# A change to a kernel

A Trainium2 kernel in raw Bass. Each change is traced through the code before it is run; then its result is given, and at the end why.

## The inputs

From the reference program:

~~~python
kernel_name = 'mk_decoder_preln_d1_seqx_r2_2d5325'
~~~

The reference program's inputs, by name, type and shape:

~~~text
x: float32 [4, 2048, 512]
ctx_1024: float32 [4, 128, 512]
mask_BxS2_bf1: bool [4, 128]
L0_attn_qkv_w: float32 [1536, 512]
L0_attn_qkv_b: float32 [1536]
L0_attn_out_w: float32 [512, 512]
L0_attn_out_b: float32 [512]
L0_xattn_Wq: float32 [512, 512]
L0_xattn_bq: float32 [512]
L0_xattn_Wk: float32 [512, 512]
L0_xattn_bk: float32 [512]
L0_xattn_Wv: float32 [512, 512]
L0_xattn_bv: float32 [512]
L0_xattn_Wo: float32 [512, 512]
L0_xattn_bo: float32 [512]
L0_ffn_Win: float32 [512, 64]
L0_ffn_bin_: float32 [64]
L0_ffn_W1: float32 [64, 16]
L0_ffn_b1: float32 [64, 16]
L0_ffn_W2: float32 [64, 16]
L0_ffn_b2: float32 [64]
L0_ffn_Wout: float32 [64, 512]
L0_ffn_bout: float32 [512]
~~~

## The kernel

This version passes the check below. Parts that the changes do not touch are left out, as marked.

~~~python
from contextlib import ExitStack
import numpy as np
import concourse.bass as bass
from concourse import mybir
F32 = mybir.dt.float32
F32R = mybir.dt.float32r
F16 = mybir.dt.float16
U8 = mybir.dt.uint8
ALU = mybir.AluOpType
ACT = mybir.ActivationFunctionType
AX = mybir.AxisListType
P = 128
D = 512
DK = D // P
R = 4
S = 2048
H = 16
DH = D // H
C = 128
TILES = S // P
SCALE = DH ** -0.5
EPS = 1e-5
# ... lines 23 to 30 left out
def wait(eng, sem, count):
    if isinstance(count, int) and count <= 0:
        return
    eng.wait_ge(sem, count)
def wait_each(eng, *pairs):
    pairs = [(sem, count if isinstance(count, int) else eng.snap(count)) for sem, count in pairs]
    for sem, count in pairs:
# ... lines 38 to 40 left out
def run_steps(eng, step, last):
    for j in (-1, 0, 1, 2):
        step(j, j % 2)
    with eng.Fori(0, (TILES - 4) // 2) as i:
        step(2 * i + 3, 1)
        step(2 * i + 4, 0)
    for j in range(TILES - 1, last + 1):
        step(j, j % 2)
def run_self_steps(eng, step):
    for j in (-1, 0, 1, 2):
        step(j, j % 2)
# ... lines 52 to 58 stand in the diff
def has(j, shift=0):
# ... lines 60 to 66 stand in the diff
        def sem(name):
            return stack.enter_context(nc.semaphore(name))
        ident, wqkv, bout = keep["ident"], keep["wqkv"], keep["bout"]
        with ExitStack() as early:
            def sb0(name, shape, dt=F32):
                return early.enter_context(nc.sbuf_tensor(name, shape, dt))
            wk = [sb0(f"wk{h}", [P, DK, D], F32R) for h in range(2)]
            ctxT = [sb0(f"ctxT{h}", [P, DK, R * C], F32R) for h in range(2)]
            ctx = sb0("ctx", [P, R, D])
            vT = sb0("vT", [P, DK, R * C])
            with ExitStack() as later:
# ... lines 78 to 80 left out
            raw2 = sb0("raw2", [P, DK, D])
            mask = sb0("mask", [P, R * C])
            maskfill = sb0("maskfill", [P, R * C], F32R)
            raw1 = sb0("raw1", [P, DK, D])
# ... lines 85 to 87 left out
        xres = [sb(f"xres{p}", [P, R, D]) for p in range(2)]
# ... lines 89 to 92 left out
        x = [keep["x_tile"], sb("x_tile1", [P, R, D])]
        prod_pool = sb("prod_pool", [P, 2, D])
        wout = [None, sb("wout1", [P, DK, D], F32R)]
# ... lines 96 to 102 stand in the diff
        w_first = sb("w_first", [P, 3, D])
        wv = xT[1]
        khi = ctxT[1]
# ... lines 106 to 109 left out
        stats = sb("stats", [P, R, 6])
        mv = sb("mv", [P, R, 2])
        vare = sb("vare", [P, R])
        rstd = sb("rstd", [P, R])
        nmr = sb("nmr", [P, R])
        half = sb("half", [P, R])
# ... lines 116 to 118 left out
        x_in_sem = [keep["x_in"], sem("x_in1")]
        x1_out = [sem(f"x1_out{p}") for p in range(2)]
        consts, fill_set = sem("consts"), sem("fill_set")
        bn_done, mv_done, var_done, rstd_done, nmr_done, xn_done = (
            sem("bn_done"), sem("mv_done"), sem("var_done"), sem("rstd_done"), sem("nmr_done"), sem("xn_done"))
        res_done = sem("res_done")
# ... lines 125 to 132 left out
        out_psum, x1_done = sem("out_psum"), sem("x1_done")
# ... lines 134 to 141 left out
        mask_f, mask_inv, fill_ready, mask_rows = sem("mask_f"), sem("mask_inv"), sem("fill_ready"), sem("mask_rows")
        k_out, v_out, m_out = sem("k_out"), sem("v_out"), sem("m_out")
        shift_ready, w_fixed, xn_raw = sem("shift_ready"), sem("w_fixed"), sem("xn_raw")
        vscale = keep["vscale"]
        k_dram, v_dram = scratch["k"], scratch["v"]
        def chunk(c):
            cols = slice(c * D, (c + 1) * D)
            return w_in["wqkv"][:, cols], wqkv[0][:, :, cols], wqkv[1][:, :, cols]
        first = [(w_in["wv"], wv[0][:, :, :], wv[1][:, :, :]), (w_in["wk"], wk[0][:, :, :], wk[1][:, :, :]),
                 chunk(0), chunk(1), chunk(2), (w_in["wout"], wout[0][:, :, :], wout[1][:, :, :])]
# ... lines 152 to 157 stand in the diff
        blocks = "(k p) n -> p k n"
        stage_win, stage_wf = xn[:, :, 0:2 * M], xn[:, :, 2 * M:2 * M + P]
        pieces = [([(qk[:, 0, :, :], w_in["wq"].rearrange(blocks, p=P))], keep["wq"], qk[:, 0, :, :]),
                  ([(qk[:, 1, :, :], w_in["wo"].rearrange(blocks, p=P))], keep["wo"], qk[:, 1, :, :]),
                  ([(stage_win[:, :, M * z:M * z + M], w_in["win"].rearrange(blocks, p=P)) for z in range(2)],
                   keep["win"], stage_win),
                  ([(stage_wf[M * z:M * z + M, :, :], w_in["wf"].rearrange("m (k n) -> m k n", k=DK))
                    for z in range(2)], keep["wf"], stage_wf)]
        def wait_x(eng, j, p, shift):
            q = (p + shift) % 2
            count = 16 * ((j + shift) // 2 + 1) if isinstance(j, int) else 8 * (j + shift - q) + 16
# ... lines 169 to 171 left out
        def _(sp):
            def rows(j):
                return bass.ds(j * P, P) if isinstance(j, int) else bass.ds(sp.snap(j * P), P)
            def load_piece(n):
                wait(sp, p_lo, FREED[n])
                sp.dma_start(raw[SLOT[n]][:, :, :],
                             first[n][0].rearrange("(k p) n -> p k n", p=P)).then_inc(in_raw[SLOT[n]], 16)
            def store_ctx():
                sp.wait_ge(mask_rows, 1)
                sp.dma_start(scratch["mask"].rearrange("r p c -> p r c"),
                             maskfill[:, :].rearrange("p (r c) -> p r c", c=C).bitcast(F32)).then_inc(m_out, 16)
                sp.wait_ge(k_lo, DK)
                for r in range(R):
                    cols = slice(r * C, (r + 1) * C)
                    sp.dma_start(k_dram[r, :, 0, :, :], khi[:, :, cols].bitcast(F32)).then_inc(k_out, 16)
                    sp.dma_start(k_dram[r, :, 1, :, :], klo[:, :, cols].bitcast(F32)).then_inc(k_out, 16)
                sp.wait_ge(v_l, R)
                for r in range(R):
                    for a in range(2):
                        sp.dma_start(v_dram[r, :, a, :], vparts[:, r, a, :]).then_inc(v_out, 16)
            sp.dma_start(ctx[:, :, :], ctx_in.rearrange("b c d -> c b d")).then_inc(in_ctx, 16)
            load_piece(0)
            sp.dma_start(x[0][:, :, :], x_in[:, 0:P, :].rearrange("t p d -> p t d")).then_inc(x_in_sem[0], 16)
# ... lines 195 to 198 left out
            def step(j, p):
                if is_step(j, -1):
                    sp.wait_ge(p_lo, 3)
# ... lines 202 to 204 left out
                if has(j, 2):
                    at = rows(j + 2)
                    wait_each(sp, (xn_done, R * (j + 1)), (res_done, j + 1))
                    sp.dma_start(x[p][:, :, :],
                                 x_in[:, at, :].rearrange("t p d -> p t d")).then_inc(x_in_sem[p], 16)
                if is_step(j, TILES):
                    sp.wait_ge(qk_sum, R * TILES)
                    sp.wait_ge(xt_psum, R * TILES)
                    for n, (loads, _, _) in enumerate(pieces):
                        for dst, part in loads:
                            sp.dma_start(dst, part).then_inc(in_w[n], 16)
# ... lines 216 to 231 stand in the diff
                base = 8 * a + 4 * (t - 2)
                wait(pool, prob_done, a + 1)
                wait(pool, qkv_sb, N_QKV * (a + 1))
                wait(pool, at_psum, R * (a - 1) + t + 1)
                for s in (0, 2):
# ... lines 237 to 244 left out
                    nc.gpsimd.tensor_tensor(dst, prod_pool[:, 0, :], prod_pool[:, 1, :],
                                            ALU.add).then_inc(pool_step, 1)
                pool.wait_ge(pool_step, base + 4)
                nc.gpsimd.tensor_tensor(attn[:, t, :], attn[:, t, :], prod_pool[:, 0, :],
                                        ALU.add).then_inc(attn_pool, 1)
                pool.wait_ge(attn_pool, 2 * a + t - 1)
            def step(j, p):
                if has(j, 1):
                    wait(pool, var_done, j + 2)
                    wait(pool, xn_done, R * (j + 1))
                    nc.gpsimd.tensor_tensor(rstd[:, :], vare[:, :], half[:, :], ALU.pow).then_inc(rstd_done, 1)
# ... lines 256 to 261 left out
                    pool.wait_ge(m_out, 16)
                    pool.wait_ge(k_out, 16 * 2 * R)
# ... lines 264 to 270 stand in the diff
                        wait(pool, x1_out[p], 8 * (j - p))
                    wait_x(pool, j, p, 0)
                    for t in range(R):
                        last = nc.gpsimd.tensor_tensor(xres[p][:, t, :], x[p][:, t, :], bout[:, :], ALU.add)
                    last.then_inc(res_done, 1)
            def shift_weights(c):
# ... lines 277 to 279 left out
                nc.gpsimd.tensor_tensor(raw[SLOT[n]][:, :, :], raw[SLOT[n]][:, :, :],
                                        shift[:, c:c + 1, :].to_broadcast([P, DK, D]), ALU.add).then_inc(w_fixed, 1)
# ... lines 282 to 285 left out
            nc.gpsimd.memset(half[:, :], -0.5).then_inc(consts, 1)
# ... lines 287 to 289 left out
        def _(pe):
# ... lines 291 to 314 left out
            def step(j, p):
                def turn_free(n):
                    kind, t = TB_TURNS[n - 2] if n >= 2 else TB_TURNS[n + 6]
                    at = j if n >= 2 else j - 1
                    if kind == "a":
                        wait(pe, at_lo, R * (at - 1) + t + 1) if has(at, -1) else None
                    else:
                        wait(pe, xt_lo, R * (at + 1) + t + 1) if has(at, 1) and not is_step(at, -2) else None
# ... lines 323 to 333 left out
                def xn_T(t):
                    if not has(j, 1):
                        return
                    wait(pe, xn_done, R * (j + 1) + t + 1)
# ... lines 338 to 341 left out
                    transpose_row(n % 2, xn, t).then_inc(xt_psum, 1)
# ... lines 343 to 423 left out
        def _(act):
            def step(j, p):
                def a_hi(t):
# ... lines 427 to 431 left out
                    nc.scalar.activation(aT[t % 2][0][:, :, :].rearrange("p k n -> p (k n)"),
                                         tb[TB_TURNS.index(("a", t)) % 2][:, :], ACT.Copy).then_inc(at_hi, 1)
                def x_hi(t):
# ... lines 435 to 441 left out
                    nc.scalar.activation(xT[1 - p][0][:, :, tok], bank, ACT.Copy).then_inc(xt_hi, 1)
                def take(g):
# ... lines 444 to 453 left out
                    nc.scalar.activation(dst, qb[g % 4][:, :], ACT.Copy,
                                         scale=SCALE if c == 0 else 1.0).then_inc(qkv_sb, 1)
                def first_hi(n):
# ... lines 457 to 459 left out
                    nc.scalar.activation(first[n][1], raw[SLOT[n]][:, :, :], ACT.Copy).then_inc(p_hi, 1)
                def split_hi(n):
# ... lines 462 to 465 left out
                    act.wait_ge(qkv_psum, N_QKV * TILES)
                    for k in range(DK):
                        if n == 1:
                            last = nc.scalar.activation(whi[:, k, :], staging[:, k, :], ACT.Copy,
                                                        scale=keep["vscale"][:, k:k + 1])
                        elif k == 0:
                            last = nc.scalar.activation(whi, staging, ACT.Copy)
                    last.then_inc(w_hi, 1)
                if is_step(j, -1):
                    for k in range(DK):
                        act.wait_ge(trans, k + 1)
# ... lines 477 to 483 stand in the diff
                    wait(act, rstd_done, j + 2)
                    wait_x(act, j, p, 1)
                    wait(act, xt_psum, R * (j + 1))
                    for t in range(R):
                        last = nc.scalar.activation(xn[:, t, :], x[1 - p][:, t, :], ACT.Identity, bias=nmr[:, t:t + 1],
                                                    scale=rstd[:, t:t + 1])
                    last.then_inc(xn_raw, 1)
# ... lines 491 to 497 stand in the diff
                        if m == 2:
                            first_hi(2)
                        act.wait_ge(v_prod, m + 1)
                        nc.scalar.activation(vT[:, m, :], qb[m][:, :], ACT.Identity, bias=bkv[:, 1, m:m + 1]
                                             ).then_inc(v_sb, 1)
                if is_step(j, 0):
                    for m in range(DK):
                        act.wait_ge(k_masked, m + 1)
                        nc.scalar.activation(khi[:, m, :], kT[:, m, :], ACT.Copy).then_inc(k_hi, 1)
                split_hi(0)
                split_hi(1)
# ... lines 509 to 514 stand in the diff
                        act.wait_ge(v_trans, r + 1)
                        nc.scalar.activation(vparts[:, r, 0, :], (tb + ob)[r][:, :], ACT.Copy).then_inc(v_h, 1)
                if is_step(j, 0):
# ... lines 518 to 531 left out
            for i, name in enumerate(("bk", "bv")):
                act.dma_start(bkv[:, i, :], b_in[name]).then_inc(in_bkv, 16)
            act.dma_start(shift[:, :, :].rearrange("p c n -> p (c n)"),
                          b_in["bqkv"].rearrange("(o n) -> o n", o=1).to_broadcast([P, 3 * D])).then_inc(in_bias, 16)
            act.dma_start(w_first[:, :, :].rearrange("p c n -> p (c n)"),
                          w_in["wqkv"][0:1, :].to_broadcast([P, 3 * D])).then_inc(in_bias, 16)
# ... lines 538 to 541 left out
        def _(dve):
            def step(j, p):
                a = j - 1
                def score_mul(t):
# ... lines 546 to 551 left out
                    nc.vector.tensor_tensor(prod[:, 0:n, :], qk[:, 1, 0:n, :],
                                            qk[:, 0, t:t + 1, :].to_broadcast([P, n, D]), ALU.mult).then_inc(qk_mul, 1)
                def score_sum(t):
# ... lines 555 to 558 left out
                    nc.vector.tensor_reduce(logit[:, t, 0:n, :].rearrange("p s h -> p (s h)"),
                                            prod[:, 0:n, :].rearrange("p s (h d) -> p (s h) d", d=DH),
                                            AX.X, ALU.add).then_inc(qk_sum, 1)
                def stats_of(n, ahead):
# ... lines 563 to 565 left out
                    last.then_inc(bn_done, 1)
                    wait(dve, bn_done, n + 1)
                def variance_of(n):
                    for t in range(R):
                        last = nc.vector.bn_aggr(mv[:, t, :], stats[:, t, :])
                    last.then_inc(mv_done, 1)
                    wait(dve, mv_done, n + 1)
                    wait(dve, rstd_done, n)
                    nc.vector.tensor_scalar(vare[:, :], mv[:, :, 1], EPS, None, ALU.add).then_inc(var_done, 1)
                def shift_mean():
                    if not has(j, 1):
                        return
                    wait(dve, rstd_done, j + 2)
                    wait(dve, xn_done, R * (j + 1))
# ... lines 580 to 751 left out
            def keys():
                dve.wait_ge(in_bkv, 32)
                for m in range(DK):
                    dve.wait_ge(k_prod, m + 1)
                    nc.vector.scalar_tensor_tensor(out=kT[:, m, :], in0=qb[m][:, :], scalar=bkv[:, 0, m:m + 1], in1=mask[:, :],
                                                   op0=ALU.add, op1=ALU.mult).then_inc(k_masked, 1)
            def keys_lo():
                for m in range(DK):
                    dve.wait_ge(k_hi, m + 1)
                    nc.vector.tensor_tensor(klo[:, m, :], kT[:, m, :], khi[:, m, :].bitcast(F32),
                                            ALU.subtract).then_inc(k_lo, 1)
            def values():
                for r in range(R):
                    dve.wait_ge(v_h, r + 1)
                    nc.vector.tensor_tensor(vparts[:, r, 1, :], (tb + ob)[r][:, :], vparts[:, r, 0, :], ALU.subtract).then_inc(v_l, 1)
# ... lines 767 to 790 left out
TURNS = [turn for t in range(R) for turn in slot_turns(t)]
# ... lines 792 to 803 left out
def active(j, kind, i):
    shift = {"pv": -(i == 0), "aT": -(i == 0), "wo": -(i < 2), "x2T": -(i < 3), "pT": 0,
             "xT": 1, "q": 1, "s": -1, "out": -2}[kind]
    return has(j, shift)
# ... lines 808 to 813 left out
def bank_before(j, turn):
    at = TURNS.index(turn) - 4
    while True:
        step, place = (j, at) if at >= 0 else (j - 1, at + len(TURNS))
        if isinstance(step, int) and step < -1:
            return None
        kind, i = TURNS[place]
        if active(step, kind, i):
            return kind, TURNS_OVER[kind](step, i)
# ... lines 823 to 829 stand in the diff
        def sem(name):
            return stack.enter_context(nc.semaphore(name))
        ident, vscale = keep["ident"], keep["vscale"]
        wq, wo, win, wf = keep["wq"], keep["wo"], keep["win"], keep["wf"]
# ... lines 834 to 838 left out
        b2 = sb("b2", [P, 1])
        ones = sb("ones", [P, P], F32R)
# ... lines 841 to 847 stand in the diff
        xT = [sb(f"xT_c{h}", [P, DK, 4 * P], F32R) for h in range(2)]
        q = [sb(f"q{h}", [P, DK, 4 * P], F32R) for h in range(2)]
# ... lines 850 to 854 left out
        x2T = [sb(f"x2T{h}", [P, DK, 4 * P], F32R) for h in range(2)]
# ... lines 856 to 858 left out
        gT = [sb(f"gT{h}", [P, 4 * P], F32R) for h in range(2)]
        ntop = sb("ntop", [P, H])
# ... lines 861 to 868 stand in the diff
        ring = [stack.enter_context(nc.psum_tensor(f"ring{i}", [P, 512], F32)) for i in range(4)]
        psum = {k: sem(f"psum_{k}") for k in TURNS_OVER}
        taken = {k: sem(f"taken_{k}") for k in TURNS_OVER}
        hi = {k: sem(f"hi_{k}") for k in ("xT", "x2T", "aT", "pT", "q")}
        in_small = sem("in_small")
# ... lines 874 to 881 stand in the diff
        relu_done, hinged, g_hi, g_lo = sem("relu_done"), sem("hinged"), sem("g_hi"), sem("g_lo")
        stored = [[sem(f"stored{p}_{t}") for t in range(R)] for p in range(2)]
        small = [(bo[:, :], b_in["bo"].rearrange("(o n) -> o n", o=1).to_broadcast([P, D])),
                 (bf[:, :], b_in["bf"].rearrange("(o n) -> o n", o=1).to_broadcast([P, D])),
                 (bq[:, :], b_in["bq"]), (bin_[0:M, :], b_in["bin"]), (bin_[M:2 * M, :], b_in["bin"]),
                 (b2[0:M, :], b_in["b2"])]
        small += [(hinge[M * z:M * z + M, n, :], b_in[name][z]) for n, name in enumerate(("w1", "b1", "w2"))
                  for z in range(2)]
        block = stack.enter_context(nc.Block())
        @block.sync
        def _(sp):
            def load_ctx(j, p):
                row = j // 4
                rows = [row * P]
                rows = rows if isinstance(j, int) else [sp.snap(first) for first in rows]
                wait_each(sp, (scored, 16 * j), (psum["pv"], 4 * (j - 1)))
                sp.dma_start(kt[:, :, :, :].bitcast(F32), k_flat[bass.ds(rows[0], P), :, :, :]).then_inc(k_in, 16)
                sp.dma_start(fill[:, :].bitcast(F32), mask_flat[bass.ds(rows[0], P), :]).then_inc(k_in, 16)
                sp.dma_start(v[:, p, :, :], v_flat[bass.ds(rows[0], P), :, :]).then_inc(v_in[p], 16)
            k_flat = scratch["k"].rearrange("r p a m c -> (r p) a m c")
# ... lines 902 to 907 stand in the diff
                return bass.ds(first, count)
            def store(j, p, t):
                at = tokens((j - 2) * (R * P) + t * P, P)
                wait(sp, taken["out"], TURNS_OVER["out"](j, t))
                sp.dma_start(out_flat[at, :], x2[p][:, t, :]).then_inc(stored[p][t], 16)
            def step(j, p):
                if has(j, 1) and not is_step(j, -1):
# ... lines 915 to 920 stand in the diff
                    if active(j, "out", t):
                        store(j, p, t)
                if has(j, 1):
                    load_ctx(j + 1, 1 - p)
            run_steps(sp, step, TILES + 1)
            store(TILES + 1, 1, 3)
            for p in range(2):
                for t in range(R):
                    sp.wait_ge(stored[p][t], 16 * (TILES // 2))
        @block.gpsimd
        def _(pool):
            def step(j, p):
# ... lines 933 to 942 stand in the diff
                        pool.wait_ge(in_small, 16 * len(small))
                    wait(pool, taken["wo"], 4 * (j - 1) + i + 1)
                    nc.gpsimd.tensor_tensor(xr[1 - p][:, i, :], x1[:, i, :], bo[:, :], ALU.add).then_inc(res_done, 1)
                for t in range(R):
                    if active(j, "x2T", t):
                        over = TURNS_OVER["x2T"](j, t)
                        pp, tt = tile_at(t, 3, p)
                        wait(pool, var2_done, over)
                        nc.gpsimd.tensor_tensor(rstd2[:, :], vare2[:, :], half[:, 0:1], ALU.pow).then_inc(rstd2_done, 1)
                        wait(pool, psum["x2T"], over - 1)
                        nc.gpsimd.tensor_tensor(xn2[:, :], x2[pp][:, tt, :], mv2[:, 0:1].to_broadcast([P, D]),
                                                ALU.subtract).then_inc(x2m_done, 1)
                        wait(pool, x2m_done, over)
                        wait(pool, rstd2_done, over)
                        nc.gpsimd.tensor_tensor(xn2[:, :], xn2[:, :], rstd2[:, 0:1].to_broadcast([P, D]),
                                                ALU.mult).then_inc(xn2_done, 1)
                        nc.gpsimd.tensor_tensor(x2[pp][:, tt, :], x2[pp][:, tt, :], bf[:, :],
# ... lines 960 to 971 stand in the diff
                            residual(0)
                        if t == 2:
# ... lines 974 to 976 left out
            nc.gpsimd.memset(half[:, :], -0.5)
            nc.gpsimd.memset(ones[:, :].bitcast(F32), 1.0).then_inc(k_zero, 1)
            pool.wait_ge(k_zero, 1)
            run_steps(pool, step, TILES + 1)
        @block.tensor
        def _(pe):
# ... lines 983 to 996 left out
            def step(j, p):
                for t in range(R):
                    cols = slice(t * P, (t + 1) * P)
                    if has(j):
# ... lines 1001 to 1004 left out
                        for i in range(4):
                            part = slice(DH * i, DH * (i + 1))
# ... lines 1007 to 1009 left out
                        for n, (a, b) in enumerate(PASSES):
                            for m in range(DK):
                                for i in range(4):
                                    part = slice(DH * i, DH * (i + 1))
# ... lines 1014 to 1040 left out
                    if t in (1, 2) and has(j, 1):
                        for i in (2 * t - 2, 2 * t - 1):
                            wait(pe, xn_done, 4 * (j + 1) + i + 1)
                            transpose_tile(bank(j, p, ("xT", i)), xn[:, i % 2, :]).then_inc(psum["xT"], 1)
# ... lines 1045 to 1049 left out
                    if t == 3 and active(j, "s", 0):
                        wait(pe, taken["x2T"], 4 * j)
                        for i in range(2):
                            dst = bank(j, p, ("s", i))
                            part = slice(2 * P * i, 2 * P * (i + 1))
# ... lines 1055 to 1059 left out
                        transpose_tile(bank(j, p, ("x2T", t)), xn2).then_inc(psum["x2T"], 1)
# ... lines 1061 to 1081 left out
        def _(act):
# ... lines 1083 to 1085 left out
            def step(j, p):
                def hinges(first, count):
# ... lines 1088 to 1090 left out
                    for i in range(first, first + count):
                        wait(act, hinged, PAIRS * (j - 1) + i - 3)
                        nc.scalar.activation(relu[:, i % 4, :], s_sb[:, :], ACT.Relu, bias=hinge[:, 1, i:i + 1],
                                             scale=hinge[:, 0, i:i + 1]).then_inc(relu_done, 1)
                for t in range(R):
                    for g in range(4):
# ... lines 1097 to 1101 left out
                        if has(j):
# ... lines 1103 to 1106 left out
                            for h in range(4 * g, 4 * g + 4):
                                last = nc.scalar.activation(prob[:, h, :], sc[g][:, (h % 4) * C:(h % 4 + 1) * C],
                                                            ACT.Exp, bias=ntop[:, h:h + 1],
                                                            accum_out=total[:, t % 2, head_of(h):head_of(h) + 1])
# ... lines 1111 to 1132 left out
                    if t == 3 and active(j, "s", 0):
                        wait(act, hinged, PAIRS * j)
                        wait(act, psum["out"], 4 * (j - 1))
                        nc.scalar.activation(gT[0][:, :], g_sb[:, :], ACT.Copy).then_inc(g_hi, 1)
# ... lines 1137 to 1140 left out
        def _(dve):
            def take_lo(j, p, kind, i, dst, hi_part):
                wait(dve, hi[kind], TURNS_OVER[kind](j, i))
                src = ring[bank_of(p, (kind, i))][:, :]
                nc.vector.tensor_tensor(dst, src, hi_part, ALU.subtract).then_inc(taken[kind], 1)
            def step(j, p):
                def hinges(first, count):
# ... lines 1148 to 1150 left out
                    for i in range(first, first + count):
                        wait(dve, relu_done, base + i + 1)
                        wait(dve, hinged, base + i)
                        if i == 0:
                            wait(dve, g_lo, j - 1)
                            nc.vector.tensor_scalar(g_sb[:, :], relu[:, 0, :], hinge[:, 2, 0:1], b2[:, 0:1],
                                                    ALU.mult, ALU.add).then_inc(hinged, 1)
                        else:
                            nc.vector.scalar_tensor_tensor(out=g_sb[:, :], in0=relu[:, i % 4, :],
# ... lines 1160 to 1167 stand in the diff
                        if not has(j):
                            return
                        wait(dve, scored, 16 * j + 4 * t + g + 1)
# ... lines 1171 to 1175 left out
                    if two:
                        wait(dve, taken["wo"], over2)
                        nc.vector.bn_stats(stats2[:, :], x2[pp][:, tt, :]).then_inc(bn2_done, 1)
# ... lines 1179 to 1181 left out
                    if two:
                        nc.vector.bn_aggr(mv2[:, :], stats2[:, :]).then_inc(mv2_done, 1)
                        wait(dve, mv2_done, over2)
                        nc.vector.tensor_scalar(vare2[:, :], mv2[:, 1:2], EPS, None, ALU.add).then_inc(var2_done, 1)
                    tops(2)
                    tops(3)
                    if active(j, "out", t):
# ... lines 1189 to 1191 left out
                        nc.vector.tensor_tensor(x2[p][:, t, :], ring[bank_of(p, ("out", t))][:, :], x2[p][:, t, :],
                                                ALU.add).then_inc(taken["out"], 1)
                    if active(j, "pv", t):
# ... lines 1195 to 1199 left out
                        wait(dve, psum["pv"], over)
                        wait(dve, psum["aT"], over - 1)
# ... lines 1202 to 1214 stand in the diff
                            take_lo(j, p, "xT", i, xT[1][:, :, tok], xT[0][:, :, tok].bitcast(F32))
                    if active(j, "wo", t):
# ... lines 1217 to 1219 left out
                        wait(dve, res_done, over)
                        if isinstance(j, int):
                            wait(dve, stored[pw][tw], 16 * ((j - (t < 2)) // 2))
                        else:
# ... lines 1224 to 1236 stand in the diff
                            wait(dve, psum["s"], TURNS_OVER["s"](j, i))
                            nc.vector.tensor_scalar(s_sb[:, 2 * P * i:2 * P * (i + 1)],
                                                    ring[bank_of(p, ("s", i))][:, 0:2 * P], bin_[:, 0:1], None,
                                                    ALU.add).then_inc(taken["s"], 1)
                    if two:
                        tok = slice((t + 1) % 4 * P, ((t + 1) % 4 + 1) * P)
                        take_lo(j, p, "x2T", t, x2T[1][:, :, tok], x2T[0][:, :, tok].bitcast(F32))
                    if active(j, "aT", t):
                        take_lo(j, p, "aT", t, aT[1][:, :, :], aT[0][:, :, :].bitcast(F32))
                    if t == 3:
# ... lines 1247 to 1249 left out
                        for m in range(DK):
                            hinges(*HINGE_RUNS[m])
                            if has(j, 1):
                                wait(dve, hi["q"], TURNS_OVER["q"](j, m))
                                nc.vector.scalar_tensor_tensor(out=q[1][:, m, :], in0=ring[bank_of(p, ("q", m))][:, :],
                                                               scalar=bq[:, m:m + 1], in1=q[0][:, m, :].bitcast(F32),
                                                               op0=ALU.add, op1=ALU.subtract).then_inc(taken["q"], 1)
                    if has(j):
                        for g in range(4):
                            heads = slice(4 * g, 4 * g + 4)
                            take_lo(j, p, "pT", 4 * t + g, pT[1][:, heads, :], pT[0][:, heads, :])
                    if t == 3 and active(j, "s", 0):
                        wait(dve, g_hi, j)
                        nc.vector.tensor_tensor(gT[1][:, :], g_sb[:, :], gT[0][:, :].bitcast(F32),
                                                ALU.subtract).then_inc(g_lo, 1)
            nc.vector.memset(b2[M:2 * M, :], 0.0).then_inc(consts, 1)
# ... lines 1266 to 1271 stand in the diff
    with ExitStack() as stack:
        def sb(name, shape, dt=F32):
# ... lines 1274 to 1279 stand in the diff
        for name, first, width in (("wq", 0, D), ("wo", D, D), ("win", 2 * D, 2 * M), ("wf", 2 * D + 2 * M, P)):
            keep[name] = [part[:, :, first:first + width] for part in keep["wqkv"]]
        with ExitStack() as stack1:
# ... lines 1283 to 1291 stand in the diff
    nc = bacc.Bacc("TRN2", target_bir_lowering=False, num_devices=1)
    arrays = {}
    def dram(name, array):
        arrays[name] = np.ascontiguousarray(array)
        return nc.dram_tensor(name, arrays[name].shape, mybir.dt.from_np(arrays[name].dtype),
# ... lines 1297 to 1312 left out
    ctx = dram("in_ctx", given["ctx_1024"])
    mask = dram("in_mask", given["mask_BxS2_bf1"].view(np.uint8))
# ... lines 1315 to 1317 left out
~~~

## The check

Each version is built for the chip and then run in the instruction-level simulator with its race detector on. The run must end, and the outputs must be finite and agree with the reference within bounds. A version can fail by a data race, a semaphore race, a deadlock, NaN or inf, wrong values, a read of memory that it has not written, or a refusal by the build. The simulator fills memory that was never written with NaN and refuses most reads of bytes that still belong to an earlier tile.

## Change 1, to the kernel above

~~~diff
--- before.py
+++ after.py
@@ -52,7 +52,7 @@
     with eng.Fori(0, (TILES - 6) // 2) as i:
         step(2 * i + 3, 1)
         step(2 * i + 4, 0)
-    for j in range(TILES - 3, TILES + 1):
+    for j in range(TILES - 3, TILES + 2):
         step(j, j % 2)
 def is_step(j, n):
     return isinstance(j, int) and j == n
@@ -60,7 +60,7 @@
     return not isinstance(j, int) or 0 <= j + shift < TILES
 STAGES = 3
 TB_TURNS = [("x", 0), ("x", 1), ("x", 2), ("x", 3), ("a", 0), ("a", 1), ("a", 2), ("a", 3)]
-def first_block(nc, x_in, ctx_in, mask_in, x1_dram, w_in, b_in, scratch, keep):
+def first_block(nc, x_in, ctx_in, mask_in, x1_dram, st_dram, w_in, b_in, scratch, keep):
     with ExitStack() as stack:
         def sb(name, shape, dt=F32):
             return stack.enter_context(nc.sbuf_tensor(name, shape, dt))
@@ -96,7 +96,11 @@
         wout[0] = sb("wout0", [P, DK, D], F32R)
         xn = sb("xn", [P, R, D])
         xT = [[sb(f"xT{p}_{h}", [P, DK, R * P], F32R) for h in range(2)] for p in range(2)]
-        raw = [sb("raw0", [P, DK, D]), raw1, raw2]
+        with ExitStack() as early:
+            raw = [early.enter_context(nc.sbuf_tensor("raw0", [P, DK, D], F32)), raw1, raw2]
+        unused = sb("unused", [P, DK, D])
+        st = [sb(f"st{p}", [P, R, 2]) for p in range(2)]
+        sum1, ssq, vare1 = sb("sum1", [P, R]), sb("ssq", [P, R]), sb("vare1", [P, R])
         bkv = sb("bkv", [P, 2, DK])
         rvs = sb("rvs", [P, DK])
         fill = sb("fill", [P, 1])
@@ -152,6 +156,9 @@
         QKV_PIECE = (2, 3, 4)
         SLOT, USE = (0, 1, 2, 0, 1, 0), (1, 1, 1, 2, 2, 3)
         FREED = (0, 0, 0, 1, 2, 4)
+        sum1_done, mean1_done, ssq_done, var1_done, rstd1_done = (
+            sem("sum1_done"), sem("mean1_done"), sem("ssq_done"), sem("var1_done"), sem("rstd1_done"))
+        st_out = [sem(f"st_out{p}") for p in range(2)]
         N_QKV = 3 * R
         in_w = [sem(f"in_w{i}") for i in range(4)]
         w_hi, w_lo = sem("cw_hi"), sem("cw_lo")
@@ -216,16 +223,24 @@
                     sp.wait_ge(res_done, TILES - 1)
                     for q in range(2):
                         sp.wait_ge(x1_out[q], 16 * ((TILES - 2) // 2))
+                        sp.wait_ge(st_out[q], 16 * ((TILES - 2) // 2))
                     sp.dma_start(x[0][:, :, :],
                                  x1_dram[0, 0:R * P, :].rearrange("(t p) d -> p t d", p=P)).then_inc(keep["x1_in"], 16)
+                    sp.dma_start(keep["st"][:, :, :],
+                                 st_dram[0, 0:R * P, :].rearrange("(t p) c -> p t c", p=P)).then_inc(keep["x1_in"], 16)
                 if has(j, -1):
                     at = rows(j - 1)
                     wait(sp, x1_done, R * j)
                     sp.dma_start(x1_dram[:, at, :].rearrange("t p d -> p t d"),
                                  xres[1 - p][:, :, :]).then_inc(x1_out[1 - p], 16)
+                if has(j, -2):
+                    at = rows(j - 2)
+                    wait(sp, rstd1_done, j - 1)
+                    sp.dma_start(st_dram[:, at, :].rearrange("t p c -> p t c"), st[p][:, :, :]).then_inc(st_out[p], 16)
             run_self_steps(sp, step)
             for p in range(2):
                 sp.wait_ge(x1_out[p], 16 * (TILES // 2))
+                sp.wait_ge(st_out[p], 16 * (TILES // 2))
         @block.gpsimd
         def _(pool):
             def weigh(a, t):
@@ -264,7 +279,11 @@
                 if has(j, -1):
                     weigh(j - 1, 2)
                     weigh(j - 1, 3)
+                if has(j, -2):
+                    wait(pool, var1_done, j - 1)
+                    nc.gpsimd.tensor_tensor(st[p][:, :, 1], vare1[:, :], half[:, :], ALU.pow).then_inc(rstd1_done, 1)
                 if has(j):
+                    wait(pool, ssq_done, R * (j - 1))
                     if isinstance(j, int):
                         wait(pool, x1_out[p], 16 * (j // 2))
                     else:
@@ -477,7 +496,41 @@
                         nc.scalar.activation(ctxT[0][:, k, :], qb[k][:, :], ACT.Copy).then_inc(t_hi, 1)
                     first_hi(0)
                     first_hi(1)
+                def x1_sum(t):
+                    if not has(j, -2):
+                        return
+                    b = j - 2
+                    wait(act, x1_done, R * b + t + 1)
+                    wait(act, var1_done, b)
+                    nc.scalar.activation(unused[:, t, :], xres[p][:, t, :], ACT.Copy,
+                                         accum_out=sum1[:, t:t + 1]).then_inc(sum1_done, 1)
+                def x1_mean():
+                    if not has(j, -2):
+                        return
+                    b = j - 2
+                    wait(act, sum1_done, R * (b + 1))
+                    if isinstance(j, int):
+                        wait(act, st_out[p], 16 * (b // 2))
+                    else:
+                        wait(act, st_out[p], 8 * (b - p))
+                    nc.scalar.activation(st[p][:, :, 0], sum1[:, :], ACT.Copy, scale=-1.0 / D).then_inc(mean1_done, 1)
+                def x1_square(t):
+                    if not has(j, -2):
+                        return
+                    b = j - 2
+                    wait(act, mean1_done, b + 1)
+                    nc.scalar.activation(unused[:, t, :], xres[p][:, t, :], ACT.Square, bias=st[p][:, t, 0:1],
+                                         accum_out=ssq[:, t:t + 1]).then_inc(ssq_done, 1)
+                def x1_variance():
+                    if not has(j, -2):
+                        return
+                    b = j - 2
+                    wait(act, ssq_done, R * (b + 1))
+                    wait(act, rstd1_done, b)
+                    nc.scalar.activation(vare1[:, :], ssq[:, :], ACT.Copy, scale=1.0 / D, bias=EPS).then_inc(var1_done, 1)
                 take(0)
+                x1_sum(0)
+                x1_sum(1)
                 take(1)
                 if has(j, 1):
                     wait(act, nmr_done, j + 2)
@@ -491,7 +544,12 @@
                     wait(act, xn_raw, j + 2)
                     nc.scalar.activation(xn[:, :, 0], xn[:, :, 0], ACT.Copy, bias=1.0).then_inc(xn_done, R)
                 take(2)
+                x1_sum(2)
+                x1_sum(3)
+                x1_mean()
                 take(3)
+                x1_square(0)
+                x1_square(1)
                 if is_step(j, -1):
                     act.wait_ge(in_bkv, 32)
                     for m in range(DK):
@@ -509,6 +567,9 @@
                 for t in range(R):
                     take(R + t)
                     x_hi(t)
+                    if t < 2:
+                        x1_square(t + 2)
+                x1_variance()
                 if is_step(j, -1):
                     first_hi(3)
                     for r in range(R):
@@ -823,7 +884,7 @@
         at -= 4
         if at < -len(TURNS):
             return None
-def cross_block(nc, x1_dram, scratch, w_in, b_in, out, keep):
+def cross_block(nc, x1_dram, st_dram, scratch, w_in, b_in, out, keep):
     with ExitStack() as stack:
         def sb(name, shape, dt=F32):
             return stack.enter_context(nc.sbuf_tensor(name, shape, dt))
@@ -841,7 +902,7 @@
         kt = sb("kt", [P, 2, DK, C], F32R)
         fill = sb("fillrows", [P, C], F32R)
         v = sb("v_c", [C, 2, 2, D], F16)
-        x1 = keep["x_tile"]
+        x1, st = keep["x_tile"], keep["st"]
         xr = [sb(f"xr{p}", [P, R, D]) for p in range(2)]
         x2 = [sb(f"x2_{p}", [P, R, D]) for p in range(2)]
         xn = sb("xn_c", [P, 2, D])
@@ -861,8 +922,6 @@
         total = sb("total_c", [P, 2, H])
         rtotal = sb("rtotal", [P, H])
         half = sb("half_c", [P, R])
-        stats, mv, vare, rstd = (sb(f"{n}_c", sh) for n, sh in
-                                 (("stats", [P, R, 6]), ("mv", [P, R, 2]), ("vare", [P, R]), ("rstd", [P, R])))
         stats2, mv2, vare2, rstd2 = (sb(f"{n}_2", sh) for n, sh in
                                      (("stats", [P, 6]), ("mv", [P, 2]), ("vare", [P, 1]), ("rstd", [P, 1])))
         sc = [stack.enter_context(nc.psum_tensor(f"sc{m}", [P, 512], F32)) for m in range(4)]
@@ -874,8 +933,7 @@
         consts, k_zero = sem("c_consts"), sem("k_zero")
         x1_in = keep["x1_in"]
         k_in, v_in = sem("k_in"), [sem("v_in0"), sem("v_in1")]
-        bn_done, mv_done, var_done, rstd_done, xm_done, xn_done, res_done = (
-            sem(f"c_{n}") for n in ("bn", "mv", "var", "rstd", "xm", "xn", "res"))
+        xm_done, xn_done, res_done = (sem(f"c_{n}") for n in ("xm", "xn", "res"))
         bn2_done, mv2_done, var2_done, rstd2_done, x2m_done, xn2_done, bf_added = (
             sem(f"c_{n}") for n in ("bn2", "mv2", "var2", "rstd2", "x2m", "xn2", "bf_added"))
         scored, topped, exped, summed = sem("scored"), sem("topped"), sem("exped"), sem("summed")
@@ -902,6 +960,7 @@
             mask_flat = scratch["mask"].rearrange("r p c -> (r p) c")
             v_flat = scratch["v"].rearrange("r c a n -> (r c) a n")
             x1_flat = x1_dram.rearrange("r s d -> (r s) d")
+            st_flat = st_dram.rearrange("r s c -> (r s) c")
             out_flat = out.rearrange("r s d -> (r s) d")
             def tokens(first, count):
                 first = first if isinstance(first, int) else sp.snap(first)
@@ -915,6 +974,7 @@
                     at = tokens((j + 1) * (R * P), R * P)
                     wait_each(sp, (xn_done, R * (j + 1)), (res_done, R * (j + 1)))
                     sp.dma_start(x1[:, :, :], x1_flat[at, :].rearrange("(t p) d -> p t d", p=P)).then_inc(x1_in, 16)
+                    sp.dma_start(st[:, :, :], st_flat[at, :].rearrange("(t p) c -> p t c", p=P)).then_inc(x1_in, 16)
                 if active(j - 1, "out", 3):
                     store(j - 1, 1 - p, 3)
                 for t in range(R - 1):
@@ -933,10 +993,10 @@
                 def norm(i):
                     over = 4 * (j + 1) + i + 1
                     wait(pool, psum["xT"], over - 2)
-                    nc.gpsimd.tensor_tensor(xn[:, i % 2, :], x1[:, i, :], mv[:, i, 0:1].to_broadcast([P, D]),
-                                            ALU.subtract).then_inc(xm_done, 1)
+                    nc.gpsimd.tensor_tensor(xn[:, i % 2, :], x1[:, i, :], st[:, i, 0:1].to_broadcast([P, D]),
+                                            ALU.add).then_inc(xm_done, 1)
                     wait(pool, xm_done, over)
-                    nc.gpsimd.tensor_tensor(xn[:, i % 2, :], xn[:, i % 2, :], rstd[:, i:i + 1].to_broadcast([P, D]),
+                    nc.gpsimd.tensor_tensor(xn[:, i % 2, :], xn[:, i % 2, :], st[:, i, 1:2].to_broadcast([P, D]),
                                             ALU.mult).then_inc(xn_done, 1)
                 def residual(i):
                     if is_step(j, -1) and i == 0:
@@ -960,12 +1020,7 @@
                                                 ALU.add).then_inc(bf_added, 1)
                     if has(j, 1):
                         if t < 2:
-                            part = slice(2 * t, 2 * t + 2)
-                            wait(pool, var_done, 2 * (j + 1) + t + 1)
-                            nc.gpsimd.tensor_tensor(rstd[:, part], vare[:, part], half[:, part],
-                                                    ALU.pow).then_inc(rstd_done, 1)
-                            wait(pool, rstd_done, 2 * (j + 1) + t + 1)
-                            wait(pool, x1_in, 16 * (j + 2))
+                            wait(pool, x1_in, 32 * (j + 2))
                             norm(2 * t)
                             norm(2 * t + 1)
                         if t == 1:
@@ -1160,8 +1215,7 @@
                                                            scalar=hinge[:, 2, i:i + 1], in1=g_sb[:, :],
                                                            op0=ALU.mult, op1=ALU.add).then_inc(hinged, 1)
                 for t in range(R):
-                    two, one = active(j, "x2T", t), has(j, 1) and t < 2
-                    part = slice(2 * t, 2 * t + 2)
+                    two = active(j, "x2T", t)
                     over2 = TURNS_OVER["x2T"](j, t)
                     pp, tt = tile_at(t, 3, p)
                     def tops(g):
@@ -1202,13 +1256,6 @@
                         nc.vector.tensor_tensor(attn[:, :].rearrange("p (h d) -> p h d", d=DH),
                                                 ring[bank_of(p, ("pv", t))][:, :].rearrange("p (h d) -> p h d", d=DH),
                                                 bcast(rtotal[:, :], DH), ALU.mult).then_inc(taken["pv"], 1)
-                    if one:
-                        wait(dve, x1_in, 16 * (j + 2))
-                        for i in (2 * t, 2 * t + 1):
-                            last = nc.vector.bn_stats(stats[:, i, :], x1[:, i, :])
-                        last.then_inc(bn_done, 1)
-                        wait(dve, bn_done, 2 * (j + 1) + t + 1)
-                        wait(dve, xn_done, R * (j + 1))
                     if t in (1, 2) and has(j, 1):
                         for i in (2 * t - 2, 2 * t - 1):
                             tok = slice(i * P, (i + 1) * P)
@@ -1224,13 +1271,6 @@
                             wait(dve, stored[pw][tw], 8 * (j - (t < 2) - pw))
                         nc.vector.tensor_tensor(x2[pw][:, tw, :], ring[bank_of(p, ("wo", t))][:, :], xr[pw][:, tw, :],
                                                 ALU.add).then_inc(taken["wo"], 1)
-                    if one:
-                        for i in (2 * t, 2 * t + 1):
-                            last = nc.vector.bn_aggr(mv[:, i, :], stats[:, i, :])
-                        last.then_inc(mv_done, 1)
-                        wait(dve, mv_done, 2 * (j + 1) + t + 1)
-                        nc.vector.tensor_scalar(vare[:, part], mv[:, part, 1], EPS, None,
-                                                ALU.add).then_inc(var_done, 1)
                     if t == 3 and active(j, "s", 0):
                         wait(dve, relu_done, PAIRS * (j - 1))
                         for i in range(2):
@@ -1266,6 +1306,7 @@
             run_steps(dve, step, TILES + 1)
 def build_program(nc, x, ctx, mask, w, b, out, debug_x1=None):
     x1_dram = debug_x1 if debug_x1 is not None else nc.dram_tensor("x1_scratch", [R, S, D], F32).ap()
+    st_dram = nc.dram_tensor("st_scratch", [R, S, 2], F32).ap()
     scratch = {"k": nc.dram_tensor("k_scratch", [R, P, 2, DK, C], F32).ap(),
                "v": nc.dram_tensor("v_scratch", [R, C, 2, D], F16).ap(),
                "mask": nc.dram_tensor("mask_scratch", [R, P, C], F32).ap()}
@@ -1274,6 +1315,7 @@
             return stack.enter_context(nc.sbuf_tensor(name, shape, dt))
         keep = {"ident": sb("ident", [P, P]), "vscale": sb("vscale", [P, DK])}
         keep["x_tile"] = sb("x_tile0", [P, R, D])
+        keep["st"] = sb("st_c", [P, R, 2])
         keep["x_in"] = stack.enter_context(nc.semaphore("x_in0"))
         keep["x1_in"] = stack.enter_context(nc.semaphore("x1_in"))
         keep["wqkv"] = [sb(f"wqkv{h}", [P, DK, 3 * D], F32R) for h in range(2)]
@@ -1283,9 +1325,9 @@
             def sb1(name, shape, dt=F32):
                 return stack1.enter_context(nc.sbuf_tensor(name, shape, dt))
             keep["bout"] = sb1("bout", [P, D])
-            first_block(nc, x, ctx, mask, x1_dram, w, b, scratch, keep)
+            first_block(nc, x, ctx, mask, x1_dram, st_dram, w, b, scratch, keep)
         if debug_x1 is None:
-            cross_block(nc, x1_dram, scratch, w, b, out, keep)
+            cross_block(nc, x1_dram, st_dram, scratch, w, b, out, keep)
 def kernel(**inputs):
     import concourse.bacc as bacc
     from concourse.bass_utils import run_bass_kernel_spmd
~~~

### Trace

1. Hunks in order.
 - `run_self_steps`: the tail now runs j = 13..17 instead of 13..16.
 - `first_block` takes `st_dram`.
 - `raw0` moves into a stack that closes at once, then `unused` (8 KiB per partition), `st[0..1]`, `sum1`, `ssq`, `vare1` are allocated.
 - Seven semaphores are added: `sum1_done`, `mean1_done`, `ssq_done`, `var1_done`, `rstd1_done`, `st_out[0..1]`.
 - Sync queue: a store of `st[p]`, an early load of `keep["st"]`, and waits on `st_out`.
 - Pool: a `pow` into `st[p][:, :, 1]`, and `wait(pool, ssq_done, R * (j - 1))` before `xres` is rewritten.
 - ACT: `x1_sum`, `x1_mean`, `x1_square`, `x1_variance`, placed between the takes.
 - Second block: `stats, mv, vare, rstd` and four semaphores go; `st` is loaded beside `x1`, with `x1_in` counted in 32s; the norm uses add and mult from `st`; the DVE statistics are removed.
 - `build_program`: `st_scratch`, `keep["st"]`, new arguments.

2. Extra step j = 17. `has(17, 1)`, `has(17)`, `has(17, -1)` are all false; only `has(17, -2)` holds, for tile 15. `is_step(j, TILES)` fires at 16 only. The guards of `split_hi`, `take` and `x_hi` are left out, so their behaviour at 17 cannot be read; the work of `split_hi` is once-only, and the others belong to tiles j and j + 1.

3. `unused` over `raw0`. Both are `[P, DK, D]` fp32, 4·512·4 = 8192 bytes, so the second can take the first's place. Does an ACT write of `unused` meet a live `raw0`? `SLOT` gives `raw0` to pieces 0, 3 and 5, the last being `wout`. The first write to `unused` is `x1_sum(0)` at j = 2, behind `wait(act, x1_done, R * b + t + 1)` = 1. Tile 0's x1 needs its out projection, which needs both halves of `wout`, and the low half is the last read of `raw0`. The PE wait on `p_lo` is left out, but the passing code's tile 0 output depends on it. The DVE read is therefore upstream of `x1_done`, through p_lo, the matmul and `out_psum`. ACT's own read is upstream too, since the low half subtracts the high. The new name `early` rebinds the name used by `sb0`, but the printed uses of `sb0` come earlier.

4. ACT chain, b = 0 (j = 2, p = 0). `x1_sum(0..3)` wait x1_done 1..4; var1_done 0 is skipped. `x1_mean` waits sum1_done 4 and no `st_out`. `x1_square` waits mean1_done 1, which orders both the pointer bias `st[p][:, t, 0:1]` and the overwrite of `unused[:, t, :]`. `x1_variance` waits ssq_done 4.
 At b = 1 (j = 3, first loop trip), sums wait var1_done 1, so `sum1`, `ssq` and `unused` are all finished with. `x1_variance` waits rstd1_done 1 before overwriting `vare1`. At the last, b = 15: x1_done 61..64, sum1_done 64, mean1_done 16, ssq_done 64, rstd1_done 15. No same-engine read rests on issue order, which matters because the Trainium skill's VectorE page reports an accumulator output read stale by the next ScalarE op when no semaphore stands between them.

5. `st[p]` reuse. `x1_mean` waits st_out[p] at 16·(b // 2) or 8·(b − p). For b = 1, p = 1 that is 0; for b = 12 (j = 14) it is 96, six earlier even tiles; for loop j = 2i + 3, b − p = 2i gives 16i, as needed. The pool's write of column 1 follows `var1_done`, which follows that wait. The store waits rstd1_done b + 1, downstream of both columns. Each `st_out[p]` has one store in flight per slot, since the next waits for the previous through `x1_mean`, so partial DMA increments cannot stand in for one another.

6. `xres[p]`. At step j the pool rewrites it for tile j while ACT reads tile j − 2. `wait(pool, ssq_done, R * (j - 1))`: at j = 2 this is 4, all squares of tile 0; at j = 15 it is 56, tile 13. The sums precede via `mean1_done`. The x1 store and ACT only read together. Closed.

7. Does the new wait make a cycle? Pool at step j waits for ACT's `x1_square` and `x1_variance` in step j. ACT's normalisation there needs `rstd_done` j + 2, which the pool issues first in that step. Both printed `weigh` calls for tile j − 1 also precede the new `pow`. ACT's `x1_sum` needs x1 of tile j − 2, made in DVE step j − 1 from res_done j − 1, a pool step j − 2 product. `x1_mean` needs a store issued in sync step j − 2. `x1_variance` needs rstd1 from pool step j − 1. Sync step j waits res_done j + 1 before its stores, but the pool's step j needs only x1 of tile j − 2, stored in sync step j − 1. All edges go backwards; the omitted DVE order is the unseen part.

8. Hand-over at j = 16. `st_out[q]` ≥ 112 requires seven tiles per parity, 0..13; sync has issued tile 13 at j = 15, so the wait ends. The load reads tokens 0..511 of row 0, tiles 0..3, all landed. `keep["st"]` is in the outer stack and survives. Final waits of 128 are reached: tile 14 is stored at j = 16 and tile 15 at j = 17.

9. Second block counts. The first load gives 16 + 16, and `wait(pool, x1_in, 32 * (j + 2))` is 32 at j = −1. Could the two DMAs sharing `x1_in` satisfy it early? 32 is the full total of both, and the next pair is issued only after xn_done and res_done R·(j + 1), so 64 also means four complete DMAs. At j = 14 the wait is 512 = 32·16. `st` is overwritten only after `xn_done`, its last reader.

10. Removed waits. DVE's `x1_in` and `xn_done` waits protected the `bn_stats` reads of `x1` and the rewrite of `mv`, which are gone. The pool's `var_done` wait protected `vare`. `xn` is still guarded by psum["xT"] over − 2, `xr` by taken["wo"], and `x2` by its own chain. `half` is still written before `rstd2`.

11. Operands and values. `Copy` with immediate bias and scale is used elsewhere; `Square` takes a `[P, 1]` bias; all operands of pool ops are in SBUF. Column 0 holds −mean (scale −1/D), matching the switch to `ALU.add`; variance is ssq/D + EPS, then power −0.5. `st_dram[t, s, c]` matches the row order of `x1_dram`. Added SBUF is around 150 bytes; the total cannot be formed here.

12. Forecast: no fault is met. The riskiest new access is ACT's scratch write over `raw0`, closed by `wait(act, x1_done, R * b + t + 1)`; next is the `xres` rewrite, closed by the `ssq_done` wait. The residual risk lies in omitted guards and the unseen SBUF total. The version is expected to pass.

Verdict before the run: it passes the check (chance of passing: 82 in 100).

### Result

The version passed the check. It also gave the right result on a Trainium2 chip.

## Why change 1 passed

A near version failed with a data race:

~~~text
RaceCondition: Single-core race (core 0)
WRITE(raw0) without proper synchronization with prior op WRITE(fill) which is DVE instruction #1, but this WRITE is only synchronized with DVE instructions through #0. The current op is SDMA packets on HWDGE queue of SP (qSPDynamicHW) engines 0,1,2,3,4,5,6,7,8,9,10,11,12,13,14,15 (#1 on engine 0).
Prior Instruction I-3911 : DVE Memset out=[dt.float32@fill_set:[[1, 128], [1, 1]]] mode=Const constant=0  update:S[fill_ready]++1
[cut]
~~~

From that version to this one:

~~~diff
--- before.py
+++ after.py
@@ -99,5 +99,5 @@
         with ExitStack() as early:
             raw = [early.enter_context(nc.sbuf_tensor("raw0", [P, DK, D], F32)), raw1, raw2]
-        unused = sb("unused", [P, D])
+        unused = sb("unused", [P, DK, D])
         st = [sb(f"st{p}", [P, R, 2]) for p in range(2)]
         sum1, ssq, vare1 = sb("sum1", [P, R]), sb("ssq", [P, R]), sb("vare1", [P, R])
@@ -503,5 +503,5 @@
                     wait(act, x1_done, R * b + t + 1)
                     wait(act, var1_done, b)
-                    nc.scalar.activation(unused[:, :], xres[p][:, t, :], ACT.Copy,
+                    nc.scalar.activation(unused[:, t, :], xres[p][:, t, :], ACT.Copy,
                                          accum_out=sum1[:, t:t + 1]).then_inc(sum1_done, 1)
                 def x1_mean():
@@ -520,5 +520,5 @@
                     b = j - 2
                     wait(act, mean1_done, b + 1)
-                    nc.scalar.activation(unused[:, :], xres[p][:, t, :], ACT.Square, bias=st[p][:, t, 0:1],
+                    nc.scalar.activation(unused[:, t, :], xres[p][:, t, :], ACT.Square, bias=st[p][:, t, 0:1],
                                          accum_out=ssq[:, t:t + 1]).then_inc(ssq_done, 1)
                 def x1_variance():
~~~

The risky place is the early release of `raw0`. Its stack closes at once, yet `load_piece` still fills `raw[0]` by DMA for pieces 0, 3 and 5. Whatever is allocated next lands on live bytes.

`unused = sb("unused", [P, DK, D])` keeps this right. Its 4·512·4 = 8192 bytes per partition equal those of `raw0`, so `st`, `sum1`, `ssq`, `vare1`, `bkv`, `rvs` and `fill` lie beyond them. In `first_block` only `unused` shares the space, and its first write waits for `x1_done` at j = 2, which lies downstream of the `wout` piece in `raw0`.

The near version made `unused` `[P, D]`, 2048 bytes. The other 6144 bytes stayed free, and the small tensors after it fell there. The message names that pair: the SP queue's `WRITE(raw0)` against the DVE Memset of `fill`, with no wait between them. The indexing `unused[:, t, :]` goes with the new shape; it also gives each `t` its own rows, but the message does not concern that.

The rule, that closing the stack frees the bytes for the next allocation, comes from the code and the message. The Bass context manager for tensors works the same way.

The trace in hindsight. The forecast was right. Step 3 decided it: equal sizes of 8192 bytes, and the `x1_done` wait before the first write to `unused`. It did not say what equality buys, namely that `fill` and the other small tensors stay off `raw0`; step 12 credits only the wait. Steps 2, 3 and 7 rested partly on left-out lines (the guards, the `p_lo` wait, the DVE order), and the SBUF total in steps 11 and 12 was open; the result settles these for the simulator, and the chip run gave the right values.

To carry over. When a change frees a buffer that is still in use so that a scratch tensor can share its bytes, compare the two sizes and list every later allocation that could fall into a remainder, not only the scratch tensor's own first write.
